# A change to a kernel

A Trainium2 kernel in raw Bass. Each change is traced through the code before it is run; then its result is given, and at the end why.

## The inputs

The reference program's inputs, by name, type and shape:

~~~text
x: float32 [2, 64, 256]
ctx_1024: float32 [2, 1024, 256]
L0_xattn_wq: float32 [1024, 256]
L0_xattn_wk: float32 [256, 256]
L0_xattn_wv: float32 [256, 256]
L0_xattn_wo: float32 [256, 1024]
L0_xattn_q_norm_w: float32 [64]
L0_xattn_k_norm_w: float32 [64]
L0_attn_input_norm_w: float32 [256]
L0_attn_a_log: float32 [256]
L0_attn_c_out: float32 [256]
L0_attn_d_skip: float32 [256]
L0_attn_ff_norm_w: float32 [256]
L0_attn_ff_fc_w: float32 [512, 256]
L0_attn_ff_proj_w: float32 [256, 512]
L0_ffn_router_w: float32 [256, 8]
L0_ffn_router_b: float32 [8]
L0_ffn_W1: float32 [8, 256, 128]
L0_ffn_b1: float32 [8, 128]
L0_ffn_W2: float32 [8, 128, 256]
L0_ffn_b2: float32 [8, 256]
L1_xattn_Wq: float32 [256, 256]
L1_xattn_bq: float32 [256]
L1_xattn_Wk: float32 [256, 256]
L1_xattn_bk: float32 [256]
L1_xattn_Wv: float32 [256, 256]
L1_xattn_bv: float32 [256]
L1_xattn_Wo: float32 [256, 256]
L1_xattn_bo: float32 [256]
L1_attn_Wq: float32 [256, 256]
L1_attn_bq: float32 [256]
L1_attn_Wk: float32 [256, 256]
L1_attn_bk: float32 [256]
L1_attn_Wv: float32 [256, 256]
L1_attn_bv: float32 [256]
L1_attn_Wo: float32 [256, 256]
L1_attn_bo: float32 [256]
L1_ffn_gate_w: float32 [256, 16]
L1_ffn_gate_b: float32 [16]
L1_ffn_shared_wg: float32 [256, 128]
L1_ffn_shared_wu: float32 [256, 128]
L1_ffn_shared_wd: float32 [128, 256]
L1_ffn_experts_wg: float32 [16, 256, 128]
L1_ffn_experts_wu: float32 [16, 256, 128]
L1_ffn_experts_wd: float32 [16, 128, 256]
~~~

## The kernel

This version passes the check below. Parts that the changes do not touch are left out, as marked.

~~~python
from contextlib import ExitStack
import numpy as np
import concourse.bass as bass
from concourse import mybir
ALU = mybir.AluOpType
ACT = mybir.ActivationFunctionType
AX = mybir.AxisListType
F32 = mybir.dt.float32
F32R = mybir.dt.float32r
U32 = mybir.dt.uint32
P = 128
B, T, D = 2, 64, 256
KT = D // P
S = 1024
NKEY = S // P
NCTX = B * NKEY
CHUNK = 512
H0, HK0, D0 = 16, 4, 64
G0 = H0 // HK0
H1, D1 = 16, 16
GRP1 = P // (2 * D1)
TILES = B * H0 // 2
FF = 512
E0, F0 = 8, 128
E1, F1 = 16, 128
LN_EPS, RMS_EPS = 1e-5, 1e-6
FAR = -1e30
ROWS = [("inw", D), ("ffw", D), ("rb", E0),
        ("bo1", D), ("abo", D), ("gb", E1)]
COLS = [("alog", KT), ("cout", KT), ("dskip", KT), ("b1", E0), ("abq", KT), ("abk", KT), ("abv", KT),
        ("bk1", KT), ("bv1", KT), ("bq1", H1 * D1 // 64),
        ("qnw", 1), ("knw", 1)]
CONSTS = [("ident", P), ("headmask", GRP1), ("pairmask", 2 * D1), ("theta0", P), ("iota", E1)]
ROOTS = ["lnA", "lnB", "rmB", "rmC", "lnC", "lnD", "lnE", "lnF"]
KEPT = ["lnA", "n2", "lnC", "lnD", "lnE", "lnF"]
TURNS = ["lnA", "normed", "scan_out", "n2", "lnC", "lnD", "lnE", "lnF"]
def nth(order, name):
    return order.index(name) + 1
def offsets(fields):
    at, out = 0, {}
    for name, n in fields:
        out[name] = (at, n)
        at += n
    return out, at
ROW_AT, NROW = offsets(ROWS)
COL_AT, NCOL = offsets(COLS)
CONST_AT, NCONST = offsets(CONSTS)
def build(nc, t):
    with ExitStack() as ctx:
        known = {}
        def sem(name):
            if name not in known:
                known[name] = nc.alloc_semaphore(name=name)
            return known[name]
        base = -(-nc.sbuf_base // 64) * 64
        top = [base]
        def region(nbytes):
            at = top[0]
            top[0] += -(-nbytes // 32) * 32
            return at
        def place(name, shape, dt, at):
            return nc.alloc_sbuf_tensor_at(name, shape, dt, offset=at)
        def new(name, shape, dt=F32):
            return place(name, shape, dt, region(4 * int(np.prod(shape[1:]))))
# ... lines 65 to 70 left out
        wgu = place("wgu", [P, E1 + 1, KT, 2 * F1], F32, r_ctx)
        watt = place("watt", [P, 4, KT, D], F32, r_ctx + 4 * (E1 + 1) * KT * 2 * F1)
        assert ((E1 + 1) * KT * 2 * F1 + 4 * KT * D) * 4 <= 8 * KT * B * S + 16 * KT * 512
        wo0 = new("wo0", [P, 8, D])
        r_k = region(4 * 4 * B * S)
        kstack = place("kstack", [P, 4, B * S], F32R, r_k)
        wdn = place("wdn", [P, E1 + 1, D], F32, r_k)
        vals = new("vals", [P, NCTX, D])
        r_pt = region(4 * 4 * NKEY * 256)
# ... lines 80 to 107 left out
        zn = new("zn", [P, D])
        zT = new("zT", [P, KT, P])
        wide = new("wide", [P, H0 * (D0 + 1)])
        qsq = wide[:].rearrange("p (h d) -> p h d", h=H0)
        q_twice = place("q_twice", [P, H0, 2, D0], F32, r_p)
        oT = new("oT", [P, 8, B, T])
        acc = new("acc", [P, D])
        x1 = new("x1", [P, D])
# ... lines 116 to 136 left out
        banks = [ctx.enter_context(nc.psum_tensor(f"bank{i}", [P, 512], F32)) for i in range(4)]
        wide_ps = [ctx.enter_context(nc.psum_tensor(f"wide{i}", [P, 1024], F32)) for i in range(2)]
        tr_ps = banks[2:4]
        pv_ps = banks[0:2]
        W0, W1_ = wide_ps[0], wide_ps[1]
        bank_a, bank_b, bank_c, bank_d = W0[:, 0:512], W0[:, 512:1024], W1_[:, 0:512], W1_[:, 512:1024]
        def kv_bank(i):
            return banks[i % 4]
        def turn_bank(p):
            return (bank_a, bank_b)[p % 2] if p < NCTX // 2 - 2 else banks[p % 2][:]
        def k1_piece(n):
            return n % 2, slice((n // 2) * 512, (n // 2 + 1) * 512), banks[n % 2]
        def scores(l, i):
            return wide_ps[(i + 1 - l) % 2]
        def moe_bank(n):
            return (bank_a, bank_c, bank_d, bank_b)[n]
        def inv_bank(g):
            return bank_c[:, 0:D] if g == 3 else pv_ps[g % 2][:, D:2 * D]
        def row(name):
            at, n = ROW_AT[name]
            return rows[:, at:at + n]
        def col(name, i, n=1):
            at = COL_AT[name][0] + i
            return cols[:, at:at + n]
        def const(name):
            at, n = CONST_AT[name]
            return consts[:, at:at + n]
        ident = const("ident")
        q1_sb = wide[:, 0:512].rearrange("p (b g t) -> p (b g) t", g=4, b=B)
        def q1_stack(part, x):
            return qstack[part][:].rearrange("p b (g x) t -> p (b g) x t", x=GRP1)[:, :, x]
        small = {}
        def s_(name, n=1):
            if name not in small:
                small[name] = (sum(k for _, k in small.values()), n)
                assert sum(k for _, k in small.values()) <= 400
            at, n = small[name]
            return sm[:, at:at + n]
        def then(eng, ins, name, n=1):
            ins.then_inc(sem(name), 1)
            eng.wait_ge(sem(name), n)
        block = ctx.enter_context(nc.Block())
        def loaded(eng, name):
            eng.wait_ge(sem("dma_" + name), 16)
        @block.sync
        def _(sp):
            def load(name, dst, src):
                sp.dma_start(dst, src).then_inc(sem("dma_" + name), 16)
            load("x", xs[:], t["x"])
            load("wkv0", wkv_raw[0][:], t["wkv0"])
# ... lines 187 to 209 left out
            sp.wait_ge(sem("v1_mm"), NCTX)
            load("watt", watt[:], t["watt"])
            load("wgu0", wgu[:, 0:8], t["wgu"][:, 0:8])
            load("wgu1", wgu[:, 8:17], t["wgu"][:, 8:17])
            sp.wait_ge(sem("score1"), TILES)
            load("wdn", wdn[:], t["wdn"])
            sp.wait_ge(sem("exp_sum"), E1 + 1)
            sp.dma_start(t["out"], xs[:]).then_inc(sem("stored"), 16)
# ... lines 218 to 223 left out
            def rsqrt(name, n=1):
                pool.wait_ge(sem("var"), nth(ROOTS, name))
                pool.tensor_tensor(s_(name + "_rs", n), s_(name + "_ve", n), half[:, 0:n],
                                   ALU.pow).then_inc(sem("root"), 1)
            def key_rsqrt(i):
                pool.wait_ge(sem("kss"), i + 1)
                if i >= 2:
                    pool.wait_ge(sem("kn0"), i - 1)
                pool.tensor_tensor(krs[:, i % 2], kss[:, i % 2], half[:, 0:4],
                                   ALU.pow).then_inc(sem("krs"), 1)
            def ctx_lo_part(c, hf):
                n = CHUNK // 2
                pool.wait_ge(sem("ctx_hi"), 2 if c == 0 else c + 2)
                sl = slice(c * CHUNK + hf * n, c * CHUNK + (hf + 1) * n)
                pool.tensor_tensor(ctx_lo[:, :, sl], ctx_raw[:, c, :, hf * n:(hf + 1) * n],
                                   ctx_hi[:, :, sl].bitcast(F32), ALU.subtract).then_inc(sem("ctx_lo_pool"), 1)
# ... lines 240 to 260 left out
        def _(pe):
            def kv_mm(i, low=None):
                c = i // 4
                if not low and (i == 2 or i % 4 == 0):
# ... lines 265 to 272 left out
                for n, (a, w) in enumerate(parts):
                    if low is not None and low != (n == 2):
                        continue
                    if n == 1 and i == 0:
# ... lines 277 to 301 left out
            def v1_mm(*tiles):
                for i in tiles:
# ... lines 304 to 311 left out
                    for m, (x, w) in enumerate(parts):
                        for k in range(KT):
                            mm = pe.matmul(banks[2 + i % 2][:, 0:D], x[:, k, i * P:(i + 1) * P],
                                           w[:, k, D:2 * D], start=(m == 0 and k == 0),
                                           stop=(m == 2 and k == KT - 1))
                    mm.then_inc(sem("v1_mm"), 1)
            def k_turn(p):
# ... lines 319 to 325 left out
                for ft in range(2):
                    for j in range(2):
                        mm = pe.transpose(turn_bank(p)[:, (2 * ft + j) * P:(2 * ft + j + 1) * P],
                                          kn[:, (2 * p + j) % 4, ft * P:(ft + 1) * P], ident)
                mm.then_inc(sem("k_turn0"), 1)
            def turn(name, src, dst_ps):
                pe.wait_ge(sem("turn_in"), nth(TURNS, name))
                if name == "lnA":
                    loaded(pe, "consts")
                for k in range(KT):
                    mm = pe.transpose(dst_ps[:, k * P:(k + 1) * P], src[:, k * P:(k + 1) * P], ident)
                mm.then_inc(sem("turned"), 1)
            def q_turn(n):
                pe.wait_ge(sem("q_ready"), n + 1)
                if n >= 2:
                    pe.wait_ge(sem("q_lo0"), n - 1)
                dst = (bank_c, bank_d)[n % 2].rearrange("p (b h t) -> p b h t", b=B, h=4)
                for j in range(4):
                    mm = pe.transpose(dst[:, :, j, :],
                                      q_twice[:, 4 * n + j].rearrange("p x d -> p (x d)"), ident)
                mm.then_inc(sem("q_turn0"), 1)
            def score(l, i):
# ... lines 348 to 370 left out
            def p_turn(l, i):
                pe.wait_ge(sem(f"exp{l}"), i + 1)
                for hf in range(2):
                    if i >= 1:
                        pe.wait_ge(sem(f"pt_{('even', 'odd')[hf]}{l}"), i)
                    else:
                        pe.wait_ge(sem(("kn0", "v1")[l]), NCTX)
                    for j in range(4):
                        kt = 4 * hf + j
                        mm = pe.transpose(tr_ps[hf][:, j * P:(j + 1) * P],
                                          prob[:, i % 3, kt * P:(kt + 1) * P], ident)
                    mm.then_inc(sem(f"p_turn{l}"), 1)
            def inv_spread(l, g):
                pe.wait_ge(sem(f"inv_sum{l}"), g + 1)
                if g >= 2:
                    pe.wait_ge(sem(f"pv_read{l}"), g - 1)
                elif g == 0 and l == 0:
                    pe.wait_ge(sem("klo0"), NCTX)
                    pe.wait_ge(sem("v0"), NCTX)
                elif g == 0:
                    pe.wait_ge(sem("klo1"), 16)
                for j in range(4):
                    if l == 0:
                        half = slice(D0 * (j // 2), D0 * (j // 2 + 1))
                        out = inv_bank(g)[half, (j % 2) * P:(j % 2 + 1) * P]
                        inv = acc[:, D0 * j:D0 * (j + 1)]
                    else:
                        out = inv_bank(g)[32 * j:32 * j + 32, 0:P]
                        inv = acc[:, 32 * j:32 * j + 32]
                    mm = pe.matmul(out, inv, ident, start=True, stop=True)
                mm.then_inc(sem(f"inv_spread{l}"), 1)
            def pv(l, g, part):
                pe.wait_ge(sem(f"pt_even{l}"), 4 * g + 4)
                pe.wait_ge(sem(f"pt_odd{l}"), 4 * g + 4)
                b, hf = divmod(g, 2)
                for kt in range(2 * part, 2 * part + 2):
                    v = vals[:, b * NKEY + kt, :]
                    if l == 0:
                        for j in range(2):
                            mm = pe.matmul(pv_ps[g % 2][64 * j:64 * j + 64, 0:256],
                                           v[:, (2 * hf + j) * D0:(2 * hf + j + 1) * D0],
                                           pt[:, (2 * g + j) % 4, kt, :],
                                           start=(kt == 0), stop=(kt == NKEY - 1))
                    else:
                        for j in range(4):
                            f = P * hf + 32 * j
                            mm = pe.matmul(pv_ps[g % 2][32 * j:32 * j + 32, 0:P], v[:, f:f + 32],
                                           pt[:, (2 * g + j // 2) % 4, kt, (j % 2) * P:(j % 2 + 1) * P],
                                           start=(kt == 0), stop=(kt == NKEY - 1))
                if part == 3:
                    mm.then_inc(sem(f"pv{l}"), 1)
            def attention(l):
                for i in range(TILES + 6):
                    if i < TILES and (l == 1 or i >= 2):
                        score(l, i)
                    if l == 1 and i == 1:
                        v1_mm(14, 15)
                    if 2 <= i < TILES + 2:
                        p_turn(l, i - 2)
                    if i >= 6:
                        g, part = divmod(i - 6, 4)
                        if part == 0:
                            inv_spread(l, g)
                        pv(l, g, part)
            def linear(out, lhs, rhs, n):
                for k in range(n):
                    mm = pe.matmul(out, lhs(k), rhs(k), start=(k == 0), stop=(k == n - 1))
                return mm
            kv_mm(0, False)
            turn("lnA", zn, bank_a)
            kv_mm(0, True)
            for i in range(1, 4):
                kv_mm(i)
            pe.wait_ge(sem("kept"), nth(KEPT, "lnA"))
            loaded(pe, "wq0")
            for n in range(2):
                mm = linear(W1_[:, n * 512:(n + 1) * 512], lambda k: zT[:, k, :],
                            lambda k: wq0[:, k, n * 512:(n + 1) * 512], KT)
            mm.then_inc(sem("q0_mm"), 1)
            for i in range(4, NCTX):
                kv_mm(i)
                if 12 <= i < 16:
                    q_turn(i - 12)
                if i % 2 == 0 and i >= 4:
                    k_turn((i - 4) // 2)
            k_turn(NCTX // 2 - 2)
            score(0, 0)
            k_turn(NCTX // 2 - 1)
            score(0, 1)
            attention(0)
            loaded(pe, "wo0")
            for k in range(8):
                if k % 4 == 0:
                    pe.wait_ge(sem("pv_read0"), 3 + k // 4)
                mm = pe.matmul(bank_a[:, 0:D], oT[:, k].rearrange("p b t -> p (b t)"), wo0[:, k, :],
                               start=(k == 0), stop=(k == 7))
            mm.then_inc(sem("out0_mm"), 1)
            v1_mm(0, 1)
            k1_mm(0)
            k1_mm(1)
            turn("normed", normed, bank_c)
            v1_mm(2, 3, 4)
            turn("scan_out", scan_out, bank_a)
            v1_mm(5, 6)
# ... lines 475 to 479 left out
            for j in range(FF // P):
                mm = linear((bank_b, bank_c)[j // 2][:, (j % 2) * P:(j % 2 + 1) * P],
                            lambda k: fc[:, k, j * P:(j + 1) * P], lambda k: zT[:, k, :], KT)
                if j % 2 == 1:
                    mm.then_inc(sem("ff_h"), 1)
            loaded(pe, "proj")
            for k in range(FF // P):
                if k % 2 == 0:
                    pe.wait_ge(sem("ff_act"), k // 2 + 1)
                mm = pe.matmul(bank_d[:, 0:D], wide[:, k * P:(k + 1) * P], proj[:, k, :],
                               start=(k == 0), stop=(k == FF // P - 1))
            mm.then_inc(sem("ff_out"), 1)
# ... lines 492 to 496 left out
            loaded(pe, "rw0")
            linear(bank_b[:, 0:E0], lambda k: zT[:, k, :], lambda k: rw0[:, k, :],
                   KT).then_inc(sem("router_mm"), 1)
            loaded(pe, "w1")
            for e in range(E0):
                mm = linear((bank_c, bank_d)[e // 4][:, (e % 4) * P:(e % 4 + 1) * P],
                            lambda k: w1[:, k, e * F0:(e + 1) * F0], lambda k: zT[:, k, :], KT)
                if e % 4 == 3:
                    mm.then_inc(sem("moe_h"), 1)
            pe.wait_ge(sem("route0"), 1)
            pe.transpose(bank_b[0:E0, 0:P], s_("route0", E0), ident).then_inc(sem("route_turn"), 1)
            loaded(pe, "w2")
            for n in range(E0 // 2):
# ... lines 510 to 512 left out
                for j in range(2):
                    e = 2 * n + j
                    mm = pe.matmul(moe_bank(n)[:, j * D:(j + 1) * D],
                                   wide[:, e * P:(e + 1) * P], w2[:, e, :], start=True, stop=True)
                mm.then_inc(sem("moe_out"), 1)
                if n == 0:
                    pe.wait_ge(sem("routeT"), 1)
                    loaded(pe, "b2")
                    pe.matmul(bank_b[:, D:2 * D], routeT[0:E0, :], b2[0:E0, :], start=True,
                              stop=True).then_inc(sem("moe_b2"), 1)
            k1_mm(5)
            v1_mm(9, 10)
            k1_mm(6)
            v1_mm(11)
            turn("lnD", zn, bank_a)
            v1_mm(12)
            pe.wait_ge(sem("kept"), nth(KEPT, "lnD"))
            loaded(pe, "wq1")
            for g in range(4):
                mm = linear(bank_b[:, g * P:(g + 1) * P], lambda k: wq1[:, k, g * P:(g + 1) * P],
                            lambda k: zT[:, k, :], KT)
            mm.then_inc(sem("q1_mm"), 1)
            k1_mm(7)
            v1_mm(13)
            attention(1)
            def wvo_mm(k):
                linear(bank_d[:, k * D:(k + 1) * D], lambda m: watt[:, 2, m, k * P:(k + 1) * P],
                       lambda m: watt[:, 3, m, :], KT).then_inc(sem("wvo_mm"), 1)
            loaded(pe, "wo1")
            loaded(pe, "watt")
            for k in range(KT):
                if k == 1:
                    wvo_mm(0)
                pe.wait_ge(sem("pv_read1"), 3 + k)
                mm = pe.matmul(bank_a[:, 0:D], oT[:, k].rearrange("p b t -> p (b t)"), wo1[:, k, :],
                               start=(k == 0), stop=(k == KT - 1))
            mm.then_inc(sem("out1_mm"), 1)
            pe.wait_ge(sem("bv_wide"), 1)
            linear(bank_b[:, 0:D], lambda k: bv_wide[:, k, :], lambda k: watt[:, 3, k, :],
                   KT).then_inc(sem("bvo_mm"), 1)
            wvo_mm(1)
            turn("lnE", zn, bank_c)
            pe.wait_ge(sem("kept"), nth(KEPT, "lnE"))
            pe.wait_ge(sem("bvo_read"), 1)
            for j in range(2 * KT):
                mm = linear(bank_b[:, j * P:(j + 1) * P],
                            lambda k: watt[:, j // KT, k, (j % KT) * P:(j % KT + 1) * P],
                            lambda k: zT[:, k, :], KT)
            mm.then_inc(sem("att_qk"), 1)
            pe.wait_ge(sem("wvo_sb"), 1)
            linear(bank_d[:, 0:D], lambda k: zT[:, k, :], lambda k: wvo[:, k, :],
                   KT).then_inc(sem("att_v"), 1)
            pe.wait_ge(sem("att_qk_sb"), 4)
            linear(bank_a[:, 0:P], lambda k: wide[:, k * P:(k + 1) * P],
                   lambda k: wide[:, (2 + k) * P:(3 + k) * P], KT).then_inc(sem("att_s"), 1)
            pe.wait_ge(sem("att_exp"), 1)
            pe.transpose(bank_c[:, 0:P], att_e, ident).then_inc(sem("att_e_turn"), 1)
            pe.wait_ge(sem("att_eT"), 1)
            pe.wait_ge(sem("att_v_sb"), 1)
            pe.matmul(bank_b[:, 0:D], att_eT, att_v, start=True, stop=True).then_inc(sem("att_out"), 1)
            turn("lnF", zn, bank_a)
            pe.wait_ge(sem("kept"), nth(KEPT, "lnF"))
            loaded(pe, "gw1")
            linear(bank_b[:, 0:E1], lambda k: zT[:, k, :], lambda k: gw1[:, k, :],
                   KT).then_inc(sem("gate_mm"), 1)
            for n in range(E1 + 3):
                if n <= E1:
                    loaded(pe, "wgu0" if n < 8 else "wgu1")
                    if n >= 2:
                        pe.wait_ge(sem("exp_h"), n - 1)
                    for gu in range(2):
                        mm = linear(banks[n % 2][:, gu * P:(gu + 1) * P],
                                    lambda k: wgu[:, n, k, gu * F1:(gu + 1) * F1],
                                    lambda k: zT[:, k, :], KT)
                    mm.then_inc(sem("exp_gu"), 1)
                if n >= 2:
                    m = n - 2
                    if m == 0:
                        loaded(pe, "wdn")
                    pe.wait_ge(sem("exp_h"), m + 1)
                    if m >= 2:
                        pe.wait_ge(sem("exp_sum"), m - 1)
                    pe.matmul(banks[2 + m % 2][:, 0:D], hid[:, m % 2, 1, :], wdn[:, m, :],
                              start=True, stop=True).then_inc(sem("exp_dn"), 1)
        @block.scalar
        def _(act):
            def v_copy(i):
                act.wait_ge(sem("kv_mm0"), i + 1)
                if i >= 2:
                    act.wait_ge(sem("kss"), i - 1)
                if i == 0:
                    act.wait_ge(sem("eps_set"), 1)
                act.activation(ksq[:, i % 2, :, 0:D0], kv_bank(i)[:, 0:D].rearrange("p (h d) -> p h d", h=HK0),
                               ACT.Square, scale=D0 ** -0.5).then_inc(sem("ksq"), 1)
                act.activation(vals[:, i], kv_bank(i)[:, D:2 * D], ACT.Copy).then_inc(sem("v0"), 1)
            def k_hi(m):
                p, half = divmod(m, 2)
                act.wait_ge(sem("k_turn0"), p + 1)
                rows_ = slice(64 * half, 64 * half + 64)
                act.activation(kstack[rows_, half::2, 2 * p * P:(2 * p + 2) * P],
                               turn_bank(p)[rows_, :].rearrange("p (h k) -> p h k", h=2),
                               ACT.Copy).then_inc(sem("khi0"), 1)
            def k1_hi(n):
                ft, keys, bank = k1_piece(n)
                act.wait_ge(sem("k1_mm"), n + 1)
                for half in range(2):
                    rows_ = slice(64 * half, 64 * half + 64)
                    act.activation(kstack[rows_, 2 * ft + half, keys], bank[rows_, :], ACT.Identity,
                                   bias=cols[rows_, COL_AT["bk1"][0] + ft:COL_AT["bk1"][0] + ft + 1]
                                   ).then_inc(sem("khi1"), 1)
            def v1_copy(*tiles):
                for i in tiles:
                    act.wait_ge(sem("v1_mm"), i + 1)
                    if i == 0:
                        act.wait_ge(sem("pv0"), 4)
                    act.activation(vals[:, i, :], banks[2 + i % 2][:, 0:D], ACT.Copy).then_inc(sem("v1"), 1)
            def q_hi(n):
                act.wait_ge(sem("q_turn0"), n + 1)
                if n == 0:
                    act.wait_ge(sem("qk_w"), 1)
                act.activation(qstack[0][:, :, 4 * n:4 * n + 4, :],
                               (bank_c, bank_d)[n % 2].rearrange("p (b h t) -> p b h t", b=B, h=4),
                               ACT.Copy, scale=s_("qk_w")).then_inc(sem("q_hi0"), 1)
            def ctx_hi_part(c):
                loaded(act, f"ctx{c}")
                act.activation(ctx_hi[:, :, c * CHUNK:(c + 1) * CHUNK], ctx_raw[:, c],
                               ACT.Copy).then_inc(sem("ctx_hi"), 1)
            def exp(l, i):
                act.wait_ge(sem(f"nmx{l}"), i + 1)
                if i >= 3:
                    act.wait_ge(sem(f"p_turn{l}"), 2 * (i - 2))
                act.activation(prob[:, i % 3], scores(l, i)[:], ACT.Exp, bias=nmx[:, l, i:i + 1],
                               accum_out=sums[:, l, i:i + 1]).then_inc(sem(f"exp{l}"), 1)
            def pt_even(l, i):
                act.wait_ge(sem(f"p_turn{l}"), 2 * i + 1)
                if l == 0 and i == 4:
                    act.wait_ge(sem("wkv_split1"), 2)
                if i >= 8 and i % 4 == 0:
                    act.wait_ge(sem(f"pv{l}"), i // 4 - 1)
                act.activation(pt[:, (i // 2) % 4, 0:4, (i % 2) * P:(i % 2 + 1) * P],
                               tr_ps[0][:].rearrange("p (k q) -> p k q", k=4),
                               ACT.Copy).then_inc(sem(f"pt_even{l}"), 1)
            def attention(l):
                for i in range(TILES + 2):
                    if i >= 2:
                        pt_even(l, i - 2)
                    if i < TILES:
                        exp(l, i)
                    if l == 1 and i < 2:
                        v1_copy(14 + i)
# ... lines 663 to 689 left out
                if 12 <= i < 16:
                    q_hi(i - 12)
            for m in range(NCTX - 5, NCTX):
                k_hi(m)
            attention(0)
            v1_copy(0, 1)
            k1_hi(0)
            k1_hi(1)
            v1_copy(2, 3, 4, 5, 6)
            k1_hi(2)
            v1_copy(7)
            for n in range(2):
                act.wait_ge(sem("ff_h"), n + 1)
                act.activation(wide[:, n * D:(n + 1) * D], (bank_b, bank_c)[n][:, 0:D], ACT.Tanh,
                               scale=0.5).then_inc(sem("ff_tanh"), 1)
            k1_hi(3)
            k1_hi(4)
            v1_copy(8)
            act.wait_ge(sem("r_nmax"), 1)
            act.activation(s_("r_exp", E0), s_("r_logit", E0), ACT.Exp, bias=s_("r_nmax"),
                           accum_out=s_("r_sum")).then_inc(sem("r_exp"), 1)
            for e in range(E0):
                act.wait_ge(sem("moe_h"), e // 4 + 1)
                act.activation(wide[:, e * P:(e + 1) * P], (bank_c, bank_d)[e // 4][:, (e % 4) * P:(e % 4 + 1) * P],
                               ACT.Gelu, bias=col("b1", e)).then_inc(sem("moe_act"), 1)
            k1_hi(5)
            v1_copy(9, 10)
            k1_hi(6)
            v1_copy(11, 12)
            act.activation(s_("ea", KT), s_("decay", KT), ACT.Exp).then_inc(sem("exp_table"), 1)
            act.wait_ge(sem("q1_sb"), 1)
            for x in range(GRP1):
                act.activation(q1_stack(0, x), q1_sb, ACT.Copy,
                               scale=const("headmask")[:, x:x + 1]).then_inc(sem("q1_hi"), 1)
            v1_copy(13)
            k1_hi(7)
            attention(1)
            act.wait_ge(sem("wvo_mm"), 2)
            act.activation(wvo[:].rearrange("p k n -> p (k n)"), bank_d, ACT.Copy).then_inc(sem("wvo_sb"), 1)
            act.wait_ge(sem("att_v"), 1)
            act.activation(att_v, bank_d[:, 0:D], ACT.Copy).then_inc(sem("att_v_sb"), 1)
            act.wait_ge(sem("att_s"), 1)
            for n, (func, scale) in enumerate(((ACT.Relu, 1.0), (ACT.Tanh, 0.5), (ACT.Tanh, 1.0))):
                act.activation(att_parts[:, n, :], bank_a[:, 0:P], func,
                               scale=scale).then_inc(sem("att_parts"), 1)
            act.wait_ge(sem("att_nmax"), 1)
            act.activation(att_e, att_theta, ACT.Exp, bias=s_("att_nmax"),
                           accum_out=s_("att_sum")).then_inc(sem("att_exp"), 1)
            act.wait_ge(sem("g_logit"), 1)
            act.activation(s_("g_tanh", E1), s_("g_logit", E1), ACT.Tanh, scale=0.5).then_inc(sem("g_tanh"), 1)
            for n in range(E1 + 1):
                act.wait_ge(sem("exp_gu"), n + 1)
                if n >= 2:
                    act.wait_ge(sem("exp_h"), n - 1)
                act.activation(hid[:, n % 2, 0, :], banks[n % 2][:, 0:P], ACT.Tanh,
                               scale=0.5).then_inc(sem("exp_tanh"), 1)
        @block.vector
        def _(dve):
            count = [0]
            def link(ins):
                count[0] += 1
                ins.then_inc(sem("dve_link"), 1)
                dve.wait_ge(sem("dve_link"), count[0])
            def layer_norm(name, src, meanwhile=None):
                link(dve.bn_stats(s_("bn", 6), src))
                link(dve.bn_aggr(s_(name + "_mv", 2), s_("bn", 6)))
                dve.tensor_scalar(s_(name + "_ve"), s_(name + "_mv", 2)[:, 1:2], LN_EPS, None,
                                  ALU.add).then_inc(sem("var"), 1)
                if meanwhile is not None:
                    meanwhile()
                dve.wait_ge(sem("root"), nth(ROOTS, name))
                ins = dve.tensor_scalar(zn[:], src, s_(name + "_mv", 2)[:, 0:1], s_(name + "_rs"),
                                        ALU.subtract, ALU.mult)
                if name == "lnB":
                    link(ins)
                else:
                    then(dve, ins, "turn_in", nth(TURNS, name))
            def rms(name, src, out, weight, meanwhile=None):
                dve.tensor_tensor_reduce(scratch[:], src, src, 1.0 / D, RMS_EPS, ALU.mult, ALU.add,
                                         s_(name + "_ve")).then_inc(sem("var"), 1)
                if meanwhile is not None:
                    meanwhile()
                dve.wait_ge(sem("root"), nth(ROOTS, name))
                return dve.scalar_tensor_tensor(out, src, s_(name + "_rs"), weight, ALU.mult, ALU.mult)
            def keep_turned(name, ps):
                dve.wait_ge(sem("turned"), nth(TURNS, name))
                dve.tensor_copy(zT[:].rearrange("p k n -> p (k n)"), ps[:, 0:2 * P]
                                ).then_inc(sem("kept"), 1)
            def low(lo, src, hi, name):
                dve.tensor_tensor(lo, src, hi.bitcast(F32), ALU.subtract).then_inc(sem(name), 1)
            def key_squares(i):
                dve.wait_ge(sem("ksq"), i + 1)
                if i >= 2:
                    dve.wait_ge(sem("krs"), i - 1)
                dve.tensor_reduce(kss[:, i % 2], ksq[:, i % 2], AX.X, ALU.add).then_inc(sem("kss"), 1)
            def key_scale(i):
                dve.wait_ge(sem("krs"), i + 1)
                dve.wait_ge(sem("v0"), i + 1)
                if i >= 4:
                    dve.wait_ge(sem("k_turn0"), (i - 2) // 2)
                dve.tensor_tensor(kn[:, i % 4].rearrange("p (h d) -> p h d", h=4),
                                  kv_bank(i)[:, 0:D].rearrange("p (h d) -> p h d", h=4),
                                  krs[:, i % 2].unsqueeze(2).to_broadcast([P, 4, D0]),
                                  ALU.mult).then_inc(sem("kn0"), 1)
            def k_lo(m):
                p, half = divmod(m, 2)
                dve.wait_ge(sem("khi0"), 2 * p + 2)
                rows_, other = slice(64 * half, 64 * half + 64), slice(64 - 64 * half, 128 - 64 * half)
                keys = slice(2 * p * P, (2 * p + 2) * P)
                dve.tensor_tensor(kstack[other, half::2, keys],
                                  turn_bank(p)[rows_, :].rearrange("p (h k) -> p h k", h=2),
                                  kstack[rows_, half::2, keys].bitcast(F32),
                                  ALU.subtract).then_inc(sem("klo0"), 1)
            def q_lo(n):
                dve.wait_ge(sem("q_hi0"), n + 1)
                out = qstack[1][:, :, 4 * n:4 * n + 4, :].rearrange("p b h t -> p b (h t)")
                dve.scalar_tensor_tensor(out, (bank_c, bank_d)[n % 2].rearrange("p (b n) -> p b n", b=B),
                                         s_("qk_w"),
                                         qstack[0][:, :, 4 * n:4 * n + 4, :].bitcast(F32).rearrange(
                                             "p b h t -> p b (h t)"),
                                         ALU.mult, ALU.subtract).then_inc(sem("q_lo0"), 1)
            def k1_lo(n):
                n, half = divmod(n, 2)
                ft, keys, bank = k1_piece(n)
                dve.wait_ge(sem("khi1"), 2 * n + 1 + half)
                if half == 0:
                    dve.wait_ge(sem("khi1"), 2 * n + 2)
                rows_, other = slice(64 * half, 64 * half + 64), slice(64 - 64 * half, 128 - 64 * half)
                dve.scalar_tensor_tensor(kstack[other, 2 * ft + half, keys], bank[rows_, :],
                                         cols[rows_, COL_AT["bk1"][0] + ft:COL_AT["bk1"][0] + ft + 1],
                                         kstack[rows_, 2 * ft + half, keys].bitcast(F32),
                                         ALU.add, ALU.subtract).then_inc(sem("klo1"), 1)
            def row_max(l, i):
                dve.wait_ge(sem(f"score{l}"), i + 1)
                dve.tensor_reduce(nmx[:, l, i:i + 1], scores(l, i)[:], AX.X, ALU.max,
                                  negate=True).then_inc(sem(f"nmx{l}"), 1)
            def inv_sum(l, g):
                dve.wait_ge(sem(f"exp{l}"), 4 * g + 4)
# ... lines 828 to 839 left out
            def pt_odd(l, i):
                dve.wait_ge(sem(f"p_turn{l}"), 2 * i + 2)
                if l == 0 and i == 4:
                    dve.wait_ge(sem("wkv_split1"), 2)
                if i >= 8 and i % 4 == 0:
                    dve.wait_ge(sem(f"pv{l}"), i // 4 - 1)
                dve.tensor_copy(pt[:, (i // 2) % 4, 4:8, (i % 2) * P:(i % 2 + 1) * P],
                                tr_ps[1][:].rearrange("p (k q) -> p k q", k=4)
                                ).then_inc(sem(f"pt_odd{l}"), 1)
            def inv_read(l, g):
                dve.wait_ge(sem("inv_spread%d" % l if g == 3 else "pv%d" % l), g + 1)
                if g >= 1:
                    dve.wait_ge(sem(f"pv_read{l}"), g)
                n = (D, P)[l]
                then(dve, dve.tensor_copy(inv_all[:, 0:n], inv_bank(g)[:, 0:n]), "inv_all", 4 * l + g + 1)
            def pv_read(l, g):
# ... lines 856 to 859 left out
                if l == 0:
                    dve.tensor_tensor(oT[:, 4 * hf:4 * hf + 4, b, :],
                                      pv_ps[g % 2][:, 0:256].rearrange("p (g t) -> p g t", g=4),
                                      inv_all[:].rearrange("p (g t) -> p g t", g=4),
                                      ALU.mult).then_inc(sem("pv_read0"), 1)
                else:
                    link(dve.tensor_tensor(scratch[:, 0:P], pv_ps[g % 2][:, 0:P], inv_all[:, 0:P], ALU.mult))
                    then(dve, dve.scalar_tensor_tensor(oT[:, hf, b, :], scratch[:, 0:T], col("bv1", hf),
                                                       scratch[:, T:2 * T], ALU.add, ALU.add),
                         "pv_read1", g + 1)
            def attention(l):
                for i in range(TILES + 7):
                    if i < TILES and (l == 1 or i >= 2):
                        row_max(l, i)
                    if l == 1 and i == 1:
                        k1_lo(14)
                        k1_lo(15)
                        dve.tensor_tensor(x_bias[:], xs[:], row("bo1"), ALU.add).then_inc(sem("x_bias0"), 1)
                    if 2 <= i < TILES + 2:
                        pt_odd(l, i - 2)
                    if i >= 5 and i % 4 == 1 and i < TILES + 4:
                        inv_sum(l, (i - 5) // 4)
                    if i >= 10 and i % 4 == 2:
                        pv_read(l, (i - 10) // 4)
                    if i == TILES + 3:
                        inv_read(l, 3)
            def route(name, values, n, factor, meanwhile=None):
                top, idx, w = s_(name + "_top", 8), s_(name + "_idx", 8), s_(name + "_w", 2)
                link(dve.max(top, values))
# ... lines 889 to 891 left out
                link(dve.reciprocal(s_(name + "_r"), s_(name + "_s")))
                if meanwhile is not None:
                    meanwhile()
                link(dve.tensor_scalar(w, top[:, 0:2], s_(name + "_r"), factor, ALU.mult, ALU.mult))
# ... lines 896 to 905 left out
            def ctx_lo_chunk(c):
                n = CHUNK // 2 if c == 0 else CHUNK
                dve.wait_ge(sem("ctx_hi"), 1 if c == 0 else c + 2)
                sl = slice(c * CHUNK, c * CHUNK + n)
                low(ctx_lo[:, :, sl], ctx_raw[:, c, :, 0:n], ctx_hi[:, :, sl], "ctx_lo_dve")
# ... lines 911 to 913 left out
            for i in range(NCTX + 6):
# ... lines 915 to 923 left out
                if i == 6:
                    loaded(dve, "cols")
                    dve.tensor_tensor(s_("qk_w"), col("qnw", 0), col("knw", 0), ALU.mult).then_inc(sem("qk_w"), 1)
                if 8 <= i < 12:
                    n = i - 8
# ... lines 929 to 945 left out
            dve.memset(decays[:].rearrange("p k b t -> p (k b) t")[:, :, 0:1], 0.0).then_inc(sem("decays"), 1)
            dve.tensor_copy(bv_wide[:], col("abv", 0, KT).unsqueeze(2).to_broadcast([P, KT, P])
                            ).then_inc(sem("bv_wide"), 1)
            dve.wait_ge(sem("out0_mm"), 1)
# ... lines 950 to 954 left out
            dve.wait_ge(sem("decays"), 1)
            dve.tensor_tensor_scan(scan[:], decays[:].rearrange("p k b t -> p (k b t)"), bank_c[:, 0:D],
                                   0.0, ALU.mult, ALU.add).then_inc(sem("scan"), 1)
            for k in range(KT):
                ks = slice(k * P, (k + 1) * P)
                dve.tensor_scalar(skip[:, ks], bank_c[:, ks], col("dskip", k), None,
                                  ALU.mult).then_inc(sem("skip"), 1)
            dve.wait_ge(sem("scan"), 1)
            dve.wait_ge(sem("skip"), 2)
            for k in range(KT):
                ks = slice(k * P, (k + 1) * P)
                ins = dve.scalar_tensor_tensor(scan_out[:, ks], scan[:, ks], col("cout", k), skip[:, ks],
                                               ALU.mult, ALU.add)
            ins.then_inc(sem("turn_in"), 1)
            k1_lo(1)
            dve.wait_ge(sem("turned"), nth(TURNS, "scan_out"))
            link(dve.tensor_tensor(x1[:], zn[:], bank_a[:, 0:D], ALU.add))
            rms("rmC", x1[:], normed, row("ffw"), lambda: k1_lo(2)).then_inc(sem("turn_in"), 1)
            k1_lo(3)
            keep_turned("n2", bank_a)
            link(dve.tensor_tensor(acc[:], xs[:], x1[:], ALU.add))
            k1_lo(4)
            for n in range(2):
                dve.wait_ge(sem("ff_tanh"), n + 1)
                dve.scalar_tensor_tensor(wide[:, n * D:(n + 1) * D], wide[:, n * D:(n + 1) * D], 1.0,
                                         (bank_b, bank_c)[n][:, 0:D], ALU.add,
                                         ALU.mult).then_inc(sem("ff_act"), 1)
            k1_lo(5)
# ... lines 983 to 987 left out
            dve.wait_ge(sem("router_mm"), 1)
            link(dve.tensor_tensor(s_("r_logit", E0), bank_b[:, 0:E0], row("rb"), ALU.add))
            link(dve.max(s_("r_top", 8), s_("r_logit", E0)))
            dve.tensor_scalar(s_("r_nmax"), s_("r_top", 8)[:, 0:1], -1.0, None, ALU.mult).then_inc(sem("r_nmax"), 1)
            k1_lo(7)
            dve.wait_ge(sem("r_exp"), 1)
            link(dve.reciprocal(s_("r_rsum"), s_("r_sum")))
            link(dve.tensor_scalar(s_("r_p", E0), s_("r_exp", E0), s_("r_rsum"), None, ALU.mult))
            route("route0", s_("r_p", E0), E0, 1.0)
            k1_lo(8)
            dve.wait_ge(sem("route_turn"), 1)
            dve.tensor_copy(routeT[0:E0, :], bank_b[0:E0, 0:P]).then_inc(sem("routeT"), 1)
            k1_lo(9)
            dve.wait_ge(sem("moe_b2"), 1)
            dve.tensor_tensor(acc[:], xs[:], bank_b[:, D:2 * D], ALU.add).then_inc(sem("moe_acc"), 1)
            r0 = s_("route0", E0)
            for n in range(E0 // 2):
                dve.wait_ge(sem("moe_out"), n + 1)
                dve.wait_ge(sem("moe_acc"), 2 * n + 1)
                dve.scalar_tensor_tensor(acc[:], moe_bank(n)[:, 0:D], r0[:, 2 * n:2 * n + 1], acc[:],
                                         ALU.mult, ALU.add).then_inc(sem("moe_acc"), 1)
                out, w = moe_bank(n)[:, D:2 * D], r0[:, 2 * n + 1:2 * n + 2]
                if n == 0:
                    ins = dve.tensor_scalar(scratch[:], out, w, None, ALU.mult)
                else:
                    ins = dve.scalar_tensor_tensor(scratch[:], out, w, scratch[:], ALU.mult, ALU.add)
                ins.then_inc(sem("moe_acc"), 1)
            dve.wait_ge(sem("moe_acc"), E0 + 1)
            link(dve.tensor_tensor(xs[:], acc[:], scratch[:], ALU.add))
            layer_norm("lnD", xs[:], lambda: k1_lo(10))
            k1_lo(11)
            keep_turned("lnD", bank_a)
            k1_lo(12)
            k1_lo(13)
            dve.wait_ge(sem("q1_mm"), 1)
            dve.tensor_tensor(wide[:, 0:512].rearrange("p (b g t) -> p g b t", g=4, b=B),
                              bank_b.rearrange("p (g b t) -> p g b t", g=4, b=B),
                              col("bq1", 0, 4).unsqueeze(2).unsqueeze(3).to_broadcast([P, 4, B, T]),
                              ALU.add).then_inc(sem("q1_sb"), 1)
            for x in range(GRP1):
                dve.wait_ge(sem("q1_hi"), x + 1)
                dve.scalar_tensor_tensor(q1_stack(1, x), q1_sb, const("headmask")[:, x:x + 1],
                                         q1_stack(0, x).bitcast(F32), ALU.mult,
                                         ALU.subtract).then_inc(sem("q1_lo"), 1)
            attention(1)
            dve.wait_ge(sem("x_bias0"), 1)
            dve.wait_ge(sem("out1_mm"), 1)
            link(dve.tensor_tensor(xs[:], x_bias[:], bank_a[:, 0:D], ALU.add))
            layer_norm("lnE", xs[:], lambda: (
                dve.wait_ge(sem("bvo_mm"), 1),
                dve.tensor_tensor(acc[:], bank_b[:, 0:D], row("abo"), ALU.add).then_inc(sem("bvo_read"), 1)))
            keep_turned("lnE", bank_c)
            dve.wait_ge(sem("bvo_read"), 1)
            dve.tensor_tensor(x_bias[:], acc[:], xs[:], ALU.add).then_inc(sem("x_bias"), 1)
            dve.wait_ge(sem("att_qk"), 1)
            for j in range(2 * KT):
                dve.tensor_scalar(wide[:, j * P:(j + 1) * P], bank_b[:, j * P:(j + 1) * P],
                                  col(("abq", "abk")[j // KT], j % KT), None,
                                  ALU.add).then_inc(sem("att_qk_sb"), 1)
            for n, w in enumerate((0.1, 0.1, 0.15)):
                dve.wait_ge(sem("att_parts"), n + 1)
                link(dve.scalar_tensor_tensor(att_theta, att_parts[:, n, :], w,
                                              const("theta0") if n == 0 else att_theta, ALU.mult, ALU.add))
            dve.tensor_reduce(s_("att_nmax"), att_theta, AX.X, ALU.max,
                              negate=True).then_inc(sem("att_nmax"), 1)
            dve.wait_ge(sem("att_e_turn"), 1)
            dve.tensor_copy(att_eT, bank_c[:, 0:P]).then_inc(sem("att_eT"), 1)
            link(dve.reciprocal(s_("att_rsum"), s_("att_sum")))
            dve.wait_ge(sem("x_bias"), 1)
            dve.wait_ge(sem("att_out"), 1)
            link(dve.scalar_tensor_tensor(xs[:], bank_b[:, 0:D], s_("att_rsum"), x_bias[:],
                                          ALU.mult, ALU.add))
            layer_norm("lnF", xs[:])
            keep_turned("lnF", bank_a)
            link(dve.tensor_tensor(acc[:], xs[:], zn[:], ALU.add))
            dve.wait_ge(sem("gate_mm"), 1)
            dve.tensor_tensor(s_("g_logit", E1), bank_b[:, 0:E1], row("gb"), ALU.add).then_inc(sem("g_logit"), 1)
            dve.wait_ge(sem("g_tanh"), 1)
            link(dve.tensor_scalar(s_("g_sig", E1), s_("g_tanh", E1), 1.0, 0.5, ALU.add, ALU.mult))
            def hidden(n):
                dve.wait_ge(sem("exp_tanh"), n + 1)
                link(dve.scalar_tensor_tensor(hid[:, n % 2, 0, :], hid[:, n % 2, 0, :], 1.0,
                                              banks[n % 2][:, 0:P], ALU.add, ALU.mult))
                if n >= 2:
                    dve.wait_ge(sem("exp_dn"), n - 1)
                dve.tensor_tensor(hid[:, n % 2, 1, :], hid[:, n % 2, 0, :], banks[n % 2][:, P:2 * P],
                                  ALU.mult).then_inc(sem("exp_h"), 1)
            route("route1", s_("g_sig", E1), E1, 0.5, lambda: hidden(0))
            r1 = s_("route1", E1)
            for n in range(1, E1 + 3):
                if n <= E1:
                    hidden(n)
                if n >= 2:
                    m = n - 2
                    dve.wait_ge(sem("exp_dn"), m + 1)
                    w = 0.5 if m == 0 else r1[:, m - 1:m]
                    then(dve, dve.scalar_tensor_tensor((xs if m == E1 else acc)[:], banks[2 + m % 2][:, 0:D],
                                                       w, acc[:], ALU.mult, ALU.add), "exp_sum", m + 1)
def kernel(**inputs):
# ... lines 1087 to 1089 left out
    def by_rows(w):
        return w.reshape(-1, P, w.shape[-1]).transpose(1, 0, 2)
# ... lines 1092 to 1096 left out
    consts = {
        "ident": eye,
        "headmask": (((p % 64) // D1)[:, None] == np.arange(GRP1)[None, :]) / 4.0,
        "pairmask": (p // T)[:, None] == (np.arange(2 * D1) // D1)[None, :],
        "theta0": np.where((p // T)[:, None] == (p // T)[None, :], 0.6, FAR),
        "iota": np.tile(np.arange(E1), (P, 1)),
    }
    f = "L1_ffn_"
    gu = np.concatenate([np.concatenate([a[f + "shared_wg"][None], a[f + "experts_wg"]]),
                         np.concatenate([a[f + "shared_wu"][None], a[f + "experts_wu"]])], axis=2)
    rows = {"inw": a["L0_attn_input_norm_w"],
            "ffw": a["L0_attn_ff_norm_w"], "rb": a["L0_ffn_router_b"],
            "bo1": a[L1 + "bo"], "abo": a[A + "bo"], "gb": a[f + "gate_b"]}
    on_p = lambda v: v.reshape(-1, P).T
    cols = {"alog": on_p(a["L0_attn_a_log"]), "cout": on_p(a["L0_attn_c_out"]),
            "dskip": on_p(a["L0_attn_d_skip"]), "b1": a["L0_ffn_b1"].T, "abq": on_p(a[A + "bq"]),
            "abk": on_p(a[A + "bk"]), "abv": on_p(a[A + "bv"]), "bk1": on_p(a[L1 + "bk"]), "bv1": on_p(a[L1 + "bv"]),
            "bq1": np.tile(a[L1 + "bq"].reshape(-1, 64).T, (2, 1)),
            "qnw": np.tile(a[L0 + "q_norm_w"], 2)[:, None], "knw": np.tile(a[L0 + "k_norm_w"], 2)[:, None]}
    arrays = {
# ... lines 1117 to 1128 left out
        "wq1": by_rows(np.tile(a[L1 + "Wq"].T.reshape(D, 4, 1, 64), (1, 1, 2, 1)).reshape(D, 2 * D)),
        "wo1": by_rows(a[L1 + "Wo"].T),
        "watt": np.stack([by_rows(w) for w in (a[A + "Wq"].T, a[A + "Wk"].T, a[A + "Wv"], a[A + "Wo"].T)],
                         axis=1),
        "gw1": by_rows(a[f + "gate_w"]),
        "wgu": gu.reshape(E1 + 1, KT, P, 2 * F1).transpose(2, 0, 1, 3),
        "wdn": np.concatenate([a[f + "shared_wd"][None], a[f + "experts_wd"]]).transpose(1, 0, 2),
        "rows": np.concatenate([rows[n] for n, _ in ROWS]),
        "cols": np.concatenate([cols[n] for n, _ in COLS], axis=1),
# ... lines 1138 to 1141 left out
    for name, v in arrays.items():
        fed["in_" + name] = np.ascontiguousarray(v)
        t[name] = nc.dram_tensor("in_" + name, fed["in_" + name].shape, F32, kind="ExternalInput").ap()
    t["out"] = nc.dram_tensor("out", (B * T, D), F32, kind="ExternalOutput").ap()
# ... lines 1146 to 1149 left out
~~~

## The check

Each version is built for the chip and then run in the instruction-level simulator with its race detector on. The run must end, and the outputs must be finite and agree with the reference within bounds. A version can fail by a data race, a semaphore race, a deadlock, NaN or inf, wrong values, a read of memory that it has not written, or a refusal by the build. The simulator fills memory that was never written with NaN and refuses most reads of bytes that still belong to an earlier tile. The race detector takes semaphore waits and drains, with what follows from them, as order. Queue order serves between TensorE's matmuls and transposes, except in the row-tile case below; on another engine it does not order a compute instruction's write after an earlier compute instruction's read, whatever the distance. It also counts as data races, when nothing orders them, two engines on one PSUM bank and 32-partition quadrant, reads included; two matmuls from different row tiles of one tiling mode into one bank and quadrant; and two Pool instructions in which different Q7 cores both read or both write the same 16 partitions, the cores being counted from each operand's start partition. A wait on an engine's compute instruction covers its earlier compute instructions. Most reads of SBUF or PSUM bytes last written under another tensor's name are refused, padding included.

## Change 1, to the kernel above

~~~diff
--- before.py
+++ after.py
@@ -554,15 +554,16 @@
             turn("lnE", zn, bank_c)
             pe.wait_ge(sem("kept"), nth(KEPT, "lnE"))
             pe.wait_ge(sem("bvo_read"), 1)
-            for j in range(2 * KT):
-                mm = linear(bank_b[:, j * P:(j + 1) * P],
-                            lambda k: watt[:, j // KT, k, (j % KT) * P:(j % KT + 1) * P],
-                            lambda k: zT[:, k, :], KT)
-            mm.then_inc(sem("att_qk"), 1)
+            for n in range(2):
+                for j in range(KT):
+                    mm = linear((bank_b, bank_c)[n][:, j * P:(j + 1) * P],
+                                lambda k: watt[:, n, k, j * P:(j + 1) * P], lambda k: zT[:, k, :], KT)
+                mm.then_inc(sem("att_qk"), 1)
             pe.wait_ge(sem("wvo_sb"), 1)
             linear(bank_d[:, 0:D], lambda k: zT[:, k, :], lambda k: wvo[:, k, :],
                    KT).then_inc(sem("att_v"), 1)
-            pe.wait_ge(sem("att_qk_sb"), 4)
+            pe.wait_ge(sem("att_q_sb"), KT)
+            pe.wait_ge(sem("att_k_sb"), KT)
             linear(bank_a[:, 0:P], lambda k: wide[:, k * P:(k + 1) * P],
                    lambda k: wide[:, (2 + k) * P:(3 + k) * P], KT).then_inc(sem("att_s"), 1)
             pe.wait_ge(sem("att_exp"), 1)
@@ -570,6 +571,8 @@
             pe.wait_ge(sem("att_eT"), 1)
             pe.wait_ge(sem("att_v_sb"), 1)
             pe.matmul(bank_b[:, 0:D], att_eT, att_v, start=True, stop=True).then_inc(sem("att_out"), 1)
+            for _ in range(5):
+                pe.matmul(banks[0][:, 0:D], ident, wdn[:, 0, :], start=True, stop=True)
             turn("lnF", zn, bank_a)
             pe.wait_ge(sem("kept"), nth(KEPT, "lnF"))
             loaded(pe, "gw1")
@@ -726,6 +729,10 @@
             attention(1)
             act.wait_ge(sem("wvo_mm"), 2)
             act.activation(wvo[:].rearrange("p k n -> p (k n)"), bank_d, ACT.Copy).then_inc(sem("wvo_sb"), 1)
+            act.wait_ge(sem("att_qk"), 1)
+            for j in range(KT):
+                act.activation(wide[:, j * P:(j + 1) * P], bank_b[:, j * P:(j + 1) * P], ACT.Identity,
+                               bias=col("abq", j)).then_inc(sem("att_q_sb"), 1)
             act.wait_ge(sem("att_v"), 1)
             act.activation(att_v, bank_d[:, 0:D], ACT.Copy).then_inc(sem("att_v_sb"), 1)
             act.wait_ge(sem("att_s"), 1)
@@ -1039,11 +1046,10 @@
             keep_turned("lnE", bank_c)
             dve.wait_ge(sem("bvo_read"), 1)
             dve.tensor_tensor(x_bias[:], acc[:], xs[:], ALU.add).then_inc(sem("x_bias"), 1)
-            dve.wait_ge(sem("att_qk"), 1)
-            for j in range(2 * KT):
-                dve.tensor_scalar(wide[:, j * P:(j + 1) * P], bank_b[:, j * P:(j + 1) * P],
-                                  col(("abq", "abk")[j // KT], j % KT), None,
-                                  ALU.add).then_inc(sem("att_qk_sb"), 1)
+            dve.wait_ge(sem("att_qk"), 2)
+            for j in range(KT):
+                dve.tensor_scalar(wide[:, (KT + j) * P:(KT + j + 1) * P], bank_c[:, j * P:(j + 1) * P],
+                                  col("abk", j), None, ALU.add).then_inc(sem("att_k_sb"), 1)
             for n, w in enumerate((0.1, 0.1, 0.15)):
                 dve.wait_ge(sem("att_parts"), n + 1)
                 link(dve.scalar_tensor_tensor(att_theta, att_parts[:, n, :], w,
~~~

### Trace

1. The diff by hunk.
 - PE projection: one loop of four column blocks in bank_b becomes two loops, n=0 into bank_b[:, 0:256] and n=1 into bank_c[:, 0:256]. `att_qk` now rises twice.
 - PE wait: `att_qk_sb` >= 4 becomes `att_q_sb` >= 2 and `att_k_sb` >= 2 (KT = 2).
 - PE, after `att_out`: five matmuls into banks[0][:, 0:256], stationary `ident`, moving `wdn[:, 0, :]`, with no semaphore.
 - ACT: after `wvo_sb`, a wait on `att_qk` >= 1, then two Identity activations from bank_b to wide[:, 0:256].
 - DVE: a wait on `att_qk` >= 2, then two tensor_scalars from bank_c to wide[:, 256:512], raising `att_k_sb`.

2. Indices of the projection. Before, j = 0..3 read watt[:, j // 2, k, (j % 2) * P ...]. After, n=0, j=0,1 reads watt[:, 0, k, 0:128] and [128:256]; n=1 does the same with watt[:, 1]. These are the same four products. The old destination for j=2 was bank_b[:, 256:384]; the new one is bank_c[:, 0:128]. The DVE reads bank_c[:, 0:128] with `col("abk", 0)` and writes wide[:, 256:384]; j=1 writes wide[:, 384:512]. The score matmul reads wide[:, k * P ...] and wide[:, (2 + k) * P ...], k=0,1. The values agree.

3. Is bank_c free when PE writes the keys? Its last content is `turn("lnE", zn, bank_c)`, read by the DVE in `keep_turned("lnE", bank_c)`. That read raises `kept`, and PE waits for `nth(KEPT, "lnE")` before the projection. The line closes it. The earlier DVE read of bank_c as inv_bank(3) precedes that copy's semaphore on the same engine, so the wait covers it.

4. Is bank_b free for the queries? The DVE reads the bvo product there, inside lnE's `meanwhile`, with `bvo_read`; PE waits `bvo_read` >= 1. Closed. While ACT reads bank_b after `att_qk` = 1, PE writes bank_c and later bank_d. bank_b is W0[:, 512:1024]; bank_c and bank_d are the two halves of W1_. Each is 512 fp32, one 2 KiB bank, so these are distinct banks. The Trainium skill's PSUM page counts a collision by bank and quadrant, and none arises. ACT on bank_b beside the DVE on bank_c is also disjoint.

5. Later writes to those banks. `pe.transpose(bank_c[:, 0:P], att_e, ident)` follows the wait on `att_k_sb` >= 2, so both DVE reads are done. `att_out` writes bank_b after `att_q_sb` >= 2, so both ACT reads are done. Closed by the two new PE waits.

6. wide[:, 0:256] is now written by ACT. Its earlier contents are q1_sb, read by ACT in the `q1_hi` activations and by the DVE in the `q1_lo` loop. The DVE waits on each `q1_hi`, finishes `q1_lo`, and much later raises `kept` for lnE. PE waits on that before `att_qk`, and ACT waits on `att_qk`. That chain orders both engines' reads before the ACT write. The DVE writes the other half behind the same chain. No two writers overlap.

7. Operands. Identity with a [64, 1] bias on each half was already used in `k1_hi` on `cols`. `cols` was loaded for the DVE at `loaded(dve, "cols")`, which precedes this ACT instruction through `kept` and `att_qk`. PSUM input to SBUF output is legal on ACT.

8. Does the new order deadlock? PE: wvo_mm(1), turn lnE, att_qk=1, att_qk=2, then wait `wvo_sb`. ACT: wait `wvo_mm` >= 2, raise `wvo_sb`, wait `att_qk` >= 1, two activations, then wait `att_v`. PE needs only `wvo_sb` for `att_v`. The DVE needs `att_qk` >= 2, which PE issues before any wait on the new semaphores. No cycle. `att_q_sb` has ACT alone as incrementer and `att_k_sb` the DVE alone; `att_qk` rises from PE alone, in order. No ambiguous wait.

9. The five extra matmuls, destination. banks[0] was pv_ps[0], last used in attention(1) by g=2 (g % 2 = 0) and read by the DVE. Although pv_read is partly left out, its printed `pv_read1` rises at g + 1, and PE waited `pv_read1` >= 4 at k=1 of the output projection. ACT and DVE next touch banks[0] for expert n=0, after `exp_gu` >= 1, which PE raises behind the five. Overwriting is harmless: `start=True` in the expert matmul replaces the data. Closed.

10. The five, operands. `ident` is ordered by `loaded(pe, "consts")` in turn lnA. Shapes are [128, 128] against [128, 256], output [128, 256] in one bank: legal. Who writes `wdn[:, 0, :]`? Only `load("wdn", wdn[:], t["wdn"])` on the sync queue, after `sp.wait_ge(sem("score1"), TILES)`. It raises `dma_wdn` by 16.

11. Does anything make PE wait for that DMA before these matmuls? The only printed wait is `loaded(pe, "wdn")` in the expert loop at m == 0, n = 2, which comes after them. From attention(1) to the extra matmuls PE waits on `dma_wo1`, `dma_watt`, `pv_read1`, `bv_wide`, `bvo_read`, `turn_in`, `kept`, `wvo_sb`, `att_*`. None comes from the `wdn` transfer. PE code left out lies before attention(1) is finished, or in helpers issued earlier; the load cannot start until score1 reaches 16, after the last score.

12. Could order arrive indirectly? ACT and DVE after attention(1) are printed; ACT waits on `wvo_mm`, `att_qk`, `att_v`, `att_s`, `att_nmax`; DVE on PE, Pool and ACT products. Neither waits on `dma_wdn`. `dma_watt` belongs to an earlier DMA, so its count says nothing of `wdn`'s data, and the skill's DMA page states that a transfer's data has landed once its full completion count has arrived. So the DMA write of wdn and the PE read are unordered on every schedule.

13. What shows? wdn is 17 * 256 * 4 = 17408 bytes per partition placed at r_k over kstack's 32768 bytes. If the read runs before the transfer, it finds bytes last written as kstack, which would be a refusal. The transfer is about 2.2 MB, issued once the last score ends; at the skill's rough HBM rate it takes some 6 µs once the roughly 4.5 MB of wgu ahead is drained. The rest of attention, the output projection, lnE and the attention chain come in between, so landing in time is likely. The missing order remains in either case.

14. Weighing. The bank split, wide and the new semaphores all close. The five matmuls read `wdn` before `loaded(pe, "wdn")`; that fault is certain in ordering, whatever the times. Forecast: a data race between the wdn DMA write and the PE read, with an early read of kstack's bytes as the lesser possibility.

Verdict before the run: it fails with a data race (chance of passing: 3 in 100).

### Result

The version failed with a data race.

~~~text
RaceCondition: Single-core race (core 0)
READ(wdn_59) without proper synchronization with prior op WRITE(wdn_59) that updates dma_wdn to 16, but this READ only waited on dma_wdn >= 0. The prior op is SDMA packets on HWDGE queue of SP (qSPDynamicHW) engines 0,1,2,3,4,5,6,7,8,9,10,11,12,13,14,15 (#25 on engine 0).
Prior Instruction I-143 :  SP DMACopy wait:S[score1]>=16 out=[dt.float32@wdn_59_set:[[4352, 128], [1, 4352]]] in=[dt.float32@in_wdn_set:[[4352, 128], [1, 4352]]] queue=qSPDynamicHW mode=Copy oob_is_err=True cce_op=AluOpType.bypass single_packet=False ant_dge_precooked=True  update:S[dma_wdn]+=16
Current Instruction I-1564 :  PE Matmult out=[dt.float32@bank0_set:[[512, 128], [1, 256]]] in=[dt.float32@wdn_59_set:[[4352, 128], [1, 256]], dt.float32@consts_80_set:[[308, 128], [1, 128]]] start_tensor_calc=True stop_tensor_calc=True tile_size=(128, 128) tile_position=(0, 0) 
~~~

## Trying a fix

Step 11 found this fault. I-1564 is the first added matmul, reading `wdn[:, 0, :]` into `bank0` with `dma_wdn` >= 0; I-143 is the load that raises `dma_wdn` to 16. The full count has to be awaited before the `range(5)` loop.

~~~diff
--- before.py
+++ after.py
@@ -572,4 +572,5 @@
             pe.wait_ge(sem("att_v_sb"), 1)
             pe.matmul(bank_b[:, 0:D], att_eT, att_v, start=True, stop=True).then_inc(sem("att_out"), 1)
+            loaded(pe, "wdn")
             for _ in range(5):
                 pe.matmul(banks[0][:, 0:D], ident, wdn[:, 0, :], start=True, stop=True)
~~~

All five reads now follow `dma_wdn` >= 16, so the race and the early read of `kstack` bytes both close. The load waits for `score1` to reach 16, and SP's waits ahead of it are for other PE counts, all of which PE raised by the end of `attention(1)`, so no cycle appears. No count changes, and the later `loaded(pe, "wdn")` still holds. The remaining risk is a second fault hidden behind the first, in the reuse of `banks[0]` or in ACT's writes to `wide`; the printed waits cover both. Chance of passing: 94 in 100.

The patched version passed the check.

The pass confirms that `loaded(pe, "wdn")` orders the five reads after the transfer. It does not test the bank split alone, and the patched version was not run on a chip. The patch cures the fault with a real wait. What it gives up is an overlap: the dummy matmuls, and behind them the lnF turn and the gate product, can no longer start before `wdn` has landed. The later wait at `m == 0` is now redundant. The printed change shows no other place to mend.

## Why change 1 failed

The deciding rule is on the Trainium skill's DMA page: data has landed only once the transfer's full semaphore count has arrived. Before the change the expert loop held the only PE reads of `wdn` among the printed lines, and its wait at `m == 0` stood in front of them.

On a chip (not run) the early read could fetch stale `kstack` bytes. Yet nothing reads the dummy product in banks[0], and the expert matmuls overwrite it with `start=True`. By the code the output would be unharmed, so only the checker objects to this use.

The trace in hindsight. Steps 10 and 11 decided it, and step 12 ruled out an indirect order through ACT or DVE. Recounted: 17408 bytes per partition for `wdn`, 32768 for `kstack`, about 2.2 MB and 4.5 MB for the transfers, `TILES` = 16.

Step 12 lets the DVE wait on Pool products, and the Pool code is partly left out, so the printed lines alone did not close that path. The failing result settles that no order reaches PE from `dma_wdn`. It does not settle step 13's timing guess or whether the bytes had landed; in the patched version the early read of `kstack` bytes cannot occur, since PE waits for the transfer first. Step 9 leaned on the partly left-out `pv_read`, though its increment is printed. The pass agrees with steps 2 to 9 on the bank split, the new semaphores and the reuse of banks[0].

To carry over. When a dummy or warm-up matmul is added, find the load of each operand and check that PE is already ordered after that load, by a wait on its semaphore or indirectly through another wait, even if the product is thrown away.
